# A change to a kernel

A Trainium2 kernel in raw Bass. Each change is traced through the code before it is run; then its result is given, and at the end why.

## The inputs

The reference program's inputs, by name, type and shape:

~~~text
x: float32 [8, 128, 256]
fside_S2_0: float32 [128]
ctx_2048: float32 [8, 128, 256]
L0_attn_W_q: float32 [256, 256]
L0_attn_W_kv: float32 [256, 256]
L0_attn_W_o: float32 [256, 256]
L0_xattn_k: float32 [16, 256]
L0_ffn_W1: float32 [8, 256, 512]
L0_ffn_b1: float32 [8, 512]
L0_ffn_W2: float32 [8, 512, 512]
L0_ffn_b2: float32 [8, 512]
L0_ffn_W3: float32 [8, 512, 256]
L0_ffn_b3: float32 [8, 256]
L0_ffn_Wg: float32 [256, 8]
L0_ffn_bg: float32 [8]
L1_attn_Wqa: float32 [256, 192]
L1_attn_Wqb: float32 [192, 2048]
L1_attn_Wkva: float32 [256, 128]
L1_attn_Wkvb: float32 [64, 3072]
L1_attn_Wo: float32 [2048, 256]
L1_xattn_wq: float32 [256, 256]
L1_xattn_bq: float32 [256]
L1_xattn_wkv: float32 [512, 256]
L1_xattn_bkv: float32 [512]
L1_xattn_wp: float32 [256, 256]
L1_xattn_bp: float32 [256]
L1_ffn_w_gate: float32 [1024, 256]
L1_ffn_w_up: float32 [1024, 256]
L1_ffn_w_down: float32 [256, 1024]
~~~

## The kernel

This version passes the check below. Parts that the changes do not touch are left out, as marked.

~~~python
from contextlib import ExitStack
import numpy as np
import concourse.bass as bass
from concourse import mybir
P = 128
NT = 8
D = 256
DC = D // P
NE = 8
FH = 512
FC = FH // P
CH = 8
# ... lines 13 to 63 left out
    parts["before"] = np.tile(np.tril(np.ones((NE, NE))).reshape(1, -1), (P, 1))
# ... lines 65 to 71 left out
def decoder_kernel(nc, a, out):
    with ExitStack() as ctx:
        named = {}
        def sem(name):
            if name not in named:
                named[name] = ctx.enter_context(nc.semaphore(name))
            return named[name]
        def sb(name, shape, dt=F32, scope=ctx):
            return scope.enter_context(nc.sbuf_tensor(name, shape, dt))
        bank = [ctx.enter_context(nc.psum_tensor(f"bank{k}", [P, 512], F32)) for k in range(8)]
        ncol = max(hi for _, hi in CONST_AT.values())
# ... lines 83 to 107 left out
        identb = sb("identb", [P, P], BF16)
# ... lines 109 to 113 left out
        be = sb("be", [P, 2, 2, FC])
# ... lines 115 to 297 left out
        def _(sp):
# ... lines 299 to 349 left out
            sp.wait_ge(sem("scattered"), 16 * 2 * NT)
# ... lines 351 to 389 left out
        def _(pool):
# ... lines 391 to 418 left out
            for h in range(HG):
                if h >= 2:
                    pool.wait_ge(sem("conv_psum"), 2 * (h - 1))
                for c in range(DC):
                    g = slice(CH * h, CH * h + CH)
                    nc.gpsimd.tensor_tensor(
                        kvp[:, h % 2, c, :].rearrange("p (b i j) -> p b i j", b=NT, i=CH),
                        xnT[:, c, :, g].unsqueeze(3).to_broadcast([P, NT, CH, CH]),
                        cxT[:, c, :, g].unsqueeze(2).to_broadcast([P, NT, CH, CH]),
# ... lines 428 to 432 left out
            for t in range(NT):
                for r in range(2):
                    pool.indirect_dma_start(xs[:, :], bass.IndirectOffsetOnAxis(ap=pos[:, r, t:t + 1], axis=0), xn[:, t, :], None).then_inc(sem("scattered"), 16)
# ... lines 436 to 440 left out
            def rope_q(i, u, g):
                v = qs[:, u, 4 * g:4 * g + 4, 64:128]
                pairs = v.rearrange("p h (f two) -> p h f two", two=2)
                cosb = cst["cos"].unsqueeze(1).to_broadcast([P, 4, 64])
                sinb = cst["sin"].rearrange("p (f two) -> p f two", two=2).unsqueeze(1).to_broadcast([P, 4, 32, 2])
# ... lines 446 to 452 left out
            def divide(i, j):
                u, hs = j // 4, slice(4 * (j % 4), 4 * (j % 4) + 4)
                pool.wait_ge(sem("r4_ready"), i * 8 + (j + 1))
                nc.gpsimd.tensor_tensor(sm[:, u, hs, :], sm[:, u, hs, :],
                                        rinv[:, u, hs].unsqueeze(2).to_broadcast([P, 4, P]), ALU.mult).then_inc(sem("p4_ready"), 1)
# ... lines 458 to 474 left out
            nc.gpsimd.tensor_tensor(x[:], x[:], bp5[:].unsqueeze(1).to_broadcast([P, NT, D]), ALU.add).then_inc(sem("prep5_pool"), 1)
# ... lines 476 to 480 left out
        def _(act):
# ... lines 482 to 522 left out
            nc.scalar.copy(identb[:], cst["ident"]).then_inc(sem("prep1_ready"), 1)
# ... lines 524 to 737 left out
            act.wait_ge(sem("xn_scaled"), 1)
            for t in range(SCALED_BY_VECTOR, NT):
                nc.scalar.activation(xn[:, t, :], xn[:, t, :], ACT.Copy, bias=ROUND, scale=xsc[:, 2, t:t + 1]).then_inc(sem("xn_scaled"), 1)
# ... lines 741 to 764 left out
        def _(dve):
# ... lines 766 to 785 left out
            def normalise(s, n, lo, hi):
# ... lines 787 to 794 left out
                for t in range(lo, hi):
                    nc.vector.tensor_scalar(xn[:, t, :], x[:, t, :], mv[:, t, 0:1], rs[:, t, 1:2], ALU.subtract, ALU.mult).then_inc(sem("xn_ready"), 1)
# ... lines 797 to 811 left out
            def unit_coefficients(t):
                dve.wait_ge(sem("qk_ready"), t + 1)
                for w in range(2):
                    v = qk[:, t, D * w:D * w + D].rearrange("p (a h k) -> p a h k", a=2, k=8)
                    r = rn[:, 1, 32 * t + 16 * w:32 * t + 16 * w + 16].unsqueeze(1).unsqueeze(3).to_broadcast([P, 2, 16, 8])
# ... lines 817 to 842 left out
            for k in range(4):
                two = slice(2 * k, 2 * k + 2)
                dve.wait_ge(sem("xn_ready"), NT + 2 * k + 2)
# ... lines 846 to 854 left out
            for h in range(HG):
                g = slice(CH * h, CH * h + CH)
                for lc in range(DC):
# ... lines 858 to 861 left out
                    nc.vector.tensor_tensor(yx[:, lc, :].rearrange("p (b j i) -> p b j i", b=NT, j=CH),
                                            bank[b][:].rearrange("p (b i j) -> p b j i", b=NT, i=CH),
                                            cxT[:, lc, :, g].unsqueeze(2).to_broadcast([P, NT, CH, CH]),
# ... lines 865 to 880 left out
            bg8 = bg[:].unsqueeze(1).to_broadcast([P, NT, NE])
            then(nc.vector.tensor_tensor(lg[:], bank[7][:, 0:64].rearrange("p (t e) -> p t e", e=NE), bg8, ALU.add))
            then(nc.vector.tensor_reduce(gm[:], lg[:], AX.X, ALU.max))
            nc.vector.tensor_tensor(lg[:], lg[:], gm[:].unsqueeze(2).to_broadcast([P, NT, NE]), ALU.subtract).then_inc(sem("route_ready"), 1)
# ... lines 885 to 887 left out
            then(nc.vector.tensor_tensor(gw[:], gw[:], gs[:, 1, :].unsqueeze(2).to_broadcast([P, NT, NE]), ALU.mult))
# ... lines 889 to 896 left out
            iota = cst["iota"][:, 0:NE].unsqueeze(1).to_broadcast([P, NT, NE])
            burst(nc.vector.tensor_tensor(pick[:, r], iota, topf[:, :, r:r + 1].to_broadcast([P, NT, NE]), ALU.is_equal) for r in range(2))
            nc.vector.tensor_tensor(sel[:], pick[:, 0], pick[:, 1], ALU.add).then_inc(sem("route_ready"), 1)
            burst(nc.vector.tensor_tensor(pickw[:, r], pick[:, r], top[:, :, r:r + 1].to_broadcast([P, NT, NE]), ALU.mult) for r in range(2))
# ... lines 901 to 904 left out
            count = bank[4][:, 64:128].rearrange("p (t e) -> p t e", e=NE)
            then(nc.vector.tensor_copy(pre[:, 1, :], count[:, 0, :]))
            for t in range(1, NT):
                then(nc.vector.tensor_tensor(pre[:, t + 1, :], pre[:, t, :], count[:, t, :], ALU.add))
# ... lines 909 to 911 left out
            then(nc.vector.tensor_tensor(tri[:], cst["before"].rearrange("p (e f) -> p e f", e=NE), tl[:, 0, :].unsqueeze(1).to_broadcast([P, NE, NE]), ALU.mult))
# ... lines 913 to 916 left out
            then(nc.vector.tensor_tensor(sel[:], sel[:], tl[:, 2, :].unsqueeze(1).to_broadcast([P, NT, NE]), ALU.add))
# ... lines 918 to 920 left out
            then(nc.vector.tensor_tensor(eidg[:], cst["iota"].unsqueeze(2).to_broadcast([P, 16, NE - 1]),
                                         tl[:, 1, 0:NE - 1].unsqueeze(1).to_broadcast([P, 16, NE - 1]), ALU.is_ge))
# ... lines 923 to 973 left out
            nc.vector.tensor_tensor(bkm[:], bk5[:].unsqueeze(2).to_broadcast([P, DC, 2]), cst["parity"].unsqueeze(1).to_broadcast([P, DC, 2]), ALU.mult).then_inc(sem("bkm_ready"), 1)
            for k in range(4):
                dve.wait_ge(sem("prep5_psum"), k + 1)
                nc.vector.tensor_tensor(vpad[:, 2 * k:2 * k + 2, :, 0:16], bank[VALUE_BANKS[k]][:].rearrange("p (t h d) -> p t h d", t=2, d=16),
                                        bv5[:].rearrange("p (h d) -> p h d", d=16).unsqueeze(1).to_broadcast([P, 2, H4, 16]), ALU.add).then_inc(sem("v5_ready"), 1)
# ... lines 979 to 992 left out
            def project_head(p):
                dve.wait_ge(sem("o_psum"), p + 1)
                heads = bank[1][:].rearrange("p (h d) -> p h d", h=H4)
                then(nc.vector.reciprocal(i5[:, p % 2, :].unsqueeze(2), heads[:, :, 16:17]))
                nc.vector.tensor_tensor(o5[:, p % 2, :].rearrange("p (h d) -> p h d", h=H4), heads[:, :, 0:16],
                                        i5[:, p % 2, :].unsqueeze(2).to_broadcast([P, H4, 16]), ALU.mult).then_inc(sem("o5_read"), 1)
# ... lines 999 to 1045 left out
            causal = cst["causal"].unsqueeze(1).to_broadcast([P, 4, P])
# ... lines 1047 to 1082 left out
            def quantise_x(s, low):
                dve.wait_ge(sem("xn_ready"), NT * s)
                then(nc.vector.tensor_reduce(xsc[:, 0, :], xn[:], AX.X, ALU.max, apply_absolute_value=True))
                scales(xsc[:, 1, :], xsc[:, 2, :], xsc[:, 0, :], s == 5)
                dve.sem_inc(sem("xn_scaled" if s == 6 else "scale5_ready"), 1)
                burst(nc.vector.tensor_scalar(xn[:, t, :], xn[:, t, :], xsc[:, 2, t:t + 1], ROUND, ALU.mult, ALU.add)
                      for t in range(SCALED_BY_VECTOR if s == 6 else NT))
                if s == 6:
                    dve.wait_ge(sem("xn_scaled"), 1 + NT - SCALED_BY_VECTOR)
# ... lines 1092 to 1120 left out
            dve.wait_ge(sem("prep5_pool"), 1)
            dve.wait_ge(sem("prep5_act"), 10)
            for p in range(NT + 2):
                if p < NT:
                    most(p)
                if p >= 2:
                    add_output5(p - 2)
                if 1 <= p <= NT:
                    project_head(p - 1)
                    project_rest(p - 1)
                if p == 2:
                    dve.wait_ge(sem("w6_psum"), 1)
                    then(nc.vector.tensor_scalar(fws[:, 2, :], bank[2][:, 0:3], 1.0 / (1024 * D), EPS, ALU.mult, ALU.add))
                    nc.vector.reciprocal(fws[:, 3, :], fws[:, 2, :]).then_inc(sem("w6_scale"), 1)
                if 4 <= p < 7:
                    ternary(p - 4)
            for t in range(NT - 2):
                stats(6, t)
            layernorm(6)
            quantise_x(6, -128.0)
            burst(nc.vector.tensor_scalar(fsg[:, :, w], xsc[:, 1, :], fws[:, 2, w:w + 1], None, ALU.mult) for w in range(2))
            xiT_copy(6)
            dve.sem_inc(sem("x6_added"), 2)
            def scales6(i, u):
                nc.vector.tensor_copy(fsn[:, u, :], fsg[:, bass.ds(i * 2 + u, 1), :].rearrange("p t w -> p (t w)")).then_inc(sem("fsn_ready"), 1)
            def gated(i, u):
                def step(n, ins):
                    ins.then_inc(sem("f_step"), 1)
                    dve.wait_ge(sem("f_step"), i * 10 + (5 * u + n))
                dve.wait_ge(sem("fsn_ready"), i * 2 + (u + 1))
                dve.wait_ge(sem("gu_psum"), i * 4 + (2 * u + 2))
                for k in range(2):
                    dve.wait_ge(sem("silu_ready"), i * 4 + (2 * u + k + 1))
                    ins = nc.vector.scalar_tensor_tensor(fh[:, u, 512 * k:512 * k + 512], bank[4 + k][:], fsn[:, u, 1:2], fg[:, u, 512 * k:512 * k + 512],
                                                         ALU.mult, ALU.mult)
                    step(k + 1, ins)
                step(3, nc.vector.tensor_reduce(fsd[:, u, 0:1], fh[:, u, :], AX.X, ALU.max, apply_absolute_value=True))
                step(4, nc.vector.tensor_scalar(fsd[:, u, 1:2], fsd[:, u, 0:1], 1.0 / 127.0, EPS, ALU.mult, ALU.add))
                nc.vector.reciprocal(fsd[:, u, 2:3], fsd[:, u, 1:2]).then_inc(sem("f_step"), 1)
            def quantised(i, u):
                dve.wait_ge(sem("fq_ready"), i * 2 + (u + 1))
                nc.vector.tensor_scalar(fsd[:, u, 3:4], fsd[:, u, 1:2], fws[:, 2, 2:3], None, ALU.mult).then_inc(sem("fq_step"), 1)
                nc.vector.tensor_scalar(fq[:, u, :], fq[:, u, :], -ROUND, 127.0, ALU.add, ALU.min).then_inc(sem("fq_step"), 1)
                dve.wait_ge(sem("fq_step"), i * 4 + (2 * u + 2))
                nc.vector.tensor_scalar(fhi[:, u, :], fq[:, u, :], -128.0, None, ALU.max).then_inc(sem("fhi_ready"), 1)
            def add_down(i, u):
                dve.wait_ge(sem("down_psum"), i * 2 + (u + 1))
                xt = x[:, bass.ds(i * 2 + u, 1), :].rearrange("p t d -> p (t d)")
                nc.vector.scalar_tensor_tensor(xt, bank[7][:, 0:D], fsd[:, u, 3:4], xt, ALU.mult, ALU.add).then_inc(sem("x6_added"), 1)
            last = NT // 2 - 1
            scales6(0, 0)
            scales6(0, 1)
            gated(0, 0)
            scales6(1, 0)
            gated(0, 1)
            quantised(0, 0)
            with dve.Fori(0, last - 1) as i:
                for u in range(2):
                    scales6(i + 1 + u, 1 - u)
                    gated(i + 1, u)
                    add_down(i, u)
                    quantised(i + u, 1 - u)
            scales6(last, 1)
            gated(last, 0)
            add_down(last - 1, 0)
            quantised(last - 1, 1)
            gated(last, 1)
            add_down(last - 1, 1)
            quantised(last, 0)
            quantised(last, 1)
            add_down(last, 0)
            add_down(last, 1)
# ... lines 1193 to 1198 stand in the diff
                        pe.wait_ge(sem("xn_ready"), NT * (s - 1) + 4 * half + 4)
                        for k in range(4):
                            last = nc.tensor.transpose(bank[2 * half + c][:, P * k:P * k + P], xn[:, 4 * half + k, P * c:P * c + P], ident)
                        last.then_inc(sem("xnT_psum"), 1)
            def all_xnT(s):
                pe.wait_ge(sem("xnT_act"), 2 * s)
                pe.wait_ge(sem("xnT_dve"), 2 * s)
            pe.wait_ge(sem("const_loaded"), 32)
            pe.wait_ge(sem("w1_loaded"), 48)
            for oc in range(DC):
                for dc in range(DC):
                    last = nc.tensor.transpose(bank[4][:, D * oc + P * dc:D * oc + P * dc + P], wo[:, dc, P * oc:P * oc + P], ident)
            last.then_inc(sem("prep1_psum"), 1)
            for ic in range(DC):
                for w, src in enumerate((wq, wkv)):
                    for oc in range(DC):
                        last = nc.tensor.matmul(bank[5 + ic][:, D * w:D * w + D], src[:, oc, P * ic:P * ic + P],
                                                cst["fourier"][:, D * oc:D * oc + D], start=(oc == 0), stop=(oc == DC - 1))
                last.then_inc(sem("prep1_psum"), 1)
            transposes(1)
            all_xnT(1)
            pe.wait_ge(sem("prep1_ready"), 3)
            for t in range(NT):
                if t >= 4:
                    pe.wait_ge(sem("qk_ready"), t - 3)
                for c in range(DC):
                    last = nc.tensor.matmul(bank[t % 4][:], xnT[:, c, t, :], toF[:, c, :], start=(c == 0), stop=(c == DC - 1))
                last.then_inc(sem("qk_psum"), 1)
            pe.wait_ge(sem("prep1_ready"), 1)
            for part in range(3):
                dst = (bank[7][:, 0:D], bank[7][:, D:2 * D], bank[4][:, 0:D])[part]
                for oc in range(DC):
                    last = nc.tensor.matmul(dst, cst["inverse"][:, 384 * oc + P * part:384 * oc + P * part + P], woT[:, oc, :],
                                            start=(oc == 0), stop=(oc == DC - 1))
                if part:
                    last.then_inc(sem("prep1_psum"), 1)
            pe.wait_ge(sem("prep1_ready"), 5)
            def attention_out(t):
                pe.wait_ge(sem("products_ready"), t + 1)
                if t >= 4:
                    pe.wait_ge(sem("x1_added"), t - 3)
                for j in range(4):
                    last = nc.tensor.matmul(bank[t % 4][:, 0:D], pr[:, t % 2, j, :], toO[:, min(j, 2), :], start=(j == 0), stop=(j == 3))
                last.then_inc(sem("attn_psum"), 1)
            for t in range(NT):
                b = bank[4 + t % 4]
                pe.wait_ge(sem("qkn_ready"), 2 * t + 2)
                if t >= 4:
                    pe.wait_ge(sem("kqT_ready"), t - 3)
                for part in range(2):
                    nc.tensor.matmul(b[:, P * part:P * part + P], qk[:, t, D + P * part:D + P * part + P], cst["upper"], start=True, stop=True)
                for part in range(2):
                    last = nc.tensor.transpose(b[:, D + P * part:D + P * part + P], qk[:, t, P * part:P * part + P], ident)
                last.then_inc(sem("kq_psum"), 1)
                if t >= 1:
                    attention_out(t - 1)
            attention_out(NT - 1)
            pe.wait_ge(sem("kqT_ready"), NT)
            pe.wait_ge(sem("s2_loaded"), 48)
            transposes(2)
            for k in range(4):
                pe.wait_ge(sem("wsk_ready"), k + 1)
                nc.tensor.matmul(bank[4 + k][:], cst["group8"], wsk[:, 2 * k:2 * k + 2, :].rearrange("p t d -> p (t d)"),
                                 start=True, stop=True).then_inc(sem("skip_psum"), 1)
            all_xnT(2)
            for h in range(HG):
                pe.wait_ge(sem("kvp_ready"), 2 * h + 2)
                if h >= 2:
                    pe.wait_ge(sem("yx_ready"), 2 * (h - 1))
                nc.tensor.matmul(bank[2 * (h % 2)][:], tap[:, h, 0:P], kvp[:, h % 2, 0, :], start=True, stop=True).then_inc(sem("conv_psum"), 1)
                nc.tensor.matmul(bank[2 * (h % 2) + 1][:], tap[:, h, P:2 * P], kvp[:, h % 2, 0, :], start=True, stop=False)
                nc.tensor.matmul(bank[2 * (h % 2) + 1][:], tap[:, h, 0:P], kvp[:, h % 2, 1, :], start=False, stop=True).then_inc(sem("conv_psum"), 1)
# ... lines 1271 to 1290 left out
            last.then_inc(sem("gate_psum"), 1)
            pe.wait_ge(sem("route_ready"), 3)
            for t in range(NT):
                last = nc.tensor.transpose(bank[5 + t // 4][0:NE, P * (t % 4):P * (t % 4) + P], comb[:, t, :], ident)
                if t % 4 == 3:
                    last.then_inc(sem("gate_psum"), 1)
            pe.wait_ge(sem("gate_act"), 4)
            for t in range(NT):
                last = nc.tensor.matmul(bank[t // 2][:, D * (t % 2):D * (t % 2) + D], combT[:, t, :], b3[:, :], start=True, stop=True)
                if t % 2:
                    last.then_inc(sem("gate_psum"), 1)
            pe.wait_ge(sem("w4p_loaded"), 80)
            for j in range(8):
                for k in range(2):
                    rows = slice(64 * k, 64 * k + 64)
                    last = nc.tensor.matmul(bank[5 + k][:, 64 * j:64 * j + 64], wqbT[rows, j, 0:P], wkT[rows, j, :], start=True, stop=True)
                    if j == 7:
                        last.then_inc(sem("prep4_psum"), 1)
            pe.wait_ge(sem("prep4_act"), 1)
            for j in range(8):
                for k in range(2):
                    rows = slice(64 * k, 64 * k + 64)
                    last = nc.tensor.matmul(bank[7 - 2 * k][rows, 64 * j:64 * j + 64], wqbT[rows, j, P:QL], wkT[rows, j, :], start=True, stop=True)
                    if j == 7:
                        last.then_inc(sem("prep4_psum"), 1)
            for k, b in enumerate((6, 7, 5, 6)):
                pe.wait_ge(sem("prep4_act"), k + 2)
                for j in range(2):
                    for odd in range(2):
                        h = 4 * k + 2 * j + odd
                        last = nc.tensor.matmul(bank[b][64 * odd:64 * odd + 64, D * j:D * j + D], wvT[:, h, :], (wo4a, wo4b)[h // 8][:, h % 8, :], start=True, stop=True)
                last.then_inc(sem("prep4_psum"), 1)
            pe.wait_ge(sem("prep4_act"), 8)
            pe.wait_ge(sem("b3_added"), 4)
            pe.wait_ge(sem("route_ready"), 5)
            def turn_rows(i, u):
                pe.wait_ge(sem(f"xg{u}_loaded"), i * 16 + 16)
                pe.wait_ge(sem("xgT_split"), i * 2 + (u + 1))
                for c in range(DC):
                    for b in range(2):
                        last = nc.tensor.transpose(bank[6][:, SLOTS * c + P * b:SLOTS * c + P * b + P], xg[:, u, b, P * c:P * c + P], ident)
                last.then_inc(sem("xgT_psum"), 1)
            def expert_weights(e, cols, chunks):
                return [wsp[:, bass.ds(e, 1), part, cols].rearrange("p e (c n) -> p (e c) n", c=chunks) for part in range(2)]
            passes = ((0, 0), (0, 1), (1, 0))
            def layer(n_layer, i, u, e):
                chunks, cols, inp = ((DC, W1, xgT[:, u]), (FC, W2, h1))[n_layer - 1]
                w = expert_weights(e, cols, chunks)
                for p in range(2):
                    n = i * 4 + (2 * u + p)
                    b = bank[2 * (n_layer - 1) + p]
                    pe.wait_ge(sem(f"h{n_layer}_f32"), n + 1)
                    for f in range(2 * p, 2 * p + 2):
                        for c in range(chunks):
                            if n_layer == 1:
                                pe.wait_ge(sem("xgT_split"), i * 2 + (u + 2))
                            elif f == 0:
                                pe.wait_ge(sem("h1_lo"), i * 4 + (2 * u + c // 2 + 1))
                            for a_, b_ in passes:
                                last = nc.tensor.matmul(b[:, SLOTS * (f % 2):SLOTS * (f % 2) + SLOTS], w[a_][:, c, P * f:P * f + P], inp[:, b_, c, :],
                                                        start=(c == 0 and a_ + b_ == 0), stop=(c == chunks - 1 and a_ == 1))
                    last.then_inc(sem(f"l{n_layer}_psum"), 1)
            def layer3(i, u, e):
                w = expert_weights(e, W3, FC)
                pe.wait_ge(sem("y_ready"), i * 2 + (u + 1))
                for b in range(2):
                    for c in range(FC):
                        if b == 0:
                            pe.wait_ge(sem("h2_lo"), i * 4 + (2 * u + c // 2 + 1 + CREDIT))
                        for a_, b_ in passes:
                            last = nc.tensor.matmul(bank[4 + u][:, D * b:D * b + D], h2[:, b_, c, P * b:P * b + P], w[a_][:, c, :],
                                                    start=(c == 0 and a_ + b_ == 0), stop=(c == FC - 1 and a_ == 1))
# ... lines 1363 to 1368 stand in the diff
            pe.wait_ge(sem("w_split_dve"), 6)
            layer(1, 0, 0, expert_of(0, 0))
            with pe.Fori(0, ET // 2 - 1) as i:
                for u in range(2):
                    e, e_next = expert_of(i, u), expert_of(i + u, 1 - u)
                    layer(2, i, u, e)
                    layer(1, i + u, 1 - u, e_next)
                    layer3(i, u, e)
                    turn_rows(i + 1, u)
            for j in range(ET - 3, ET):
                i, u = j // 2, j % 2
                e = expert_of(i, u)
                layer(2, i, u, e)
                if j + 1 < ET:
                    layer(1, i + u, 1 - u, expert_of(i + u, 1 - u))
                layer3(i, u, e)
                if j + 2 < ET:
                    turn_rows(i + 1, u)
            def values_of(k):
                for t in range(2 * k, 2 * k + 2):
                    for ic in range(DC):
                        last = nc.tensor.matmul(bank[VALUE_BANKS[k]][:, D * (t % 2):D * (t % 2) + D], cxT[:, ic, t, :], wkvT[:, ic, D:2 * D], start=(ic == 0), stop=(ic == DC - 1))
                last.then_inc(sem("prep5_psum"), 1)
            pe.wait_ge(sem("context5_loaded"), 48)
            pe.wait_ge(sem("cxT_loaded"), 32)
            for k in range(4):
                values_of(k)
            pe.wait_ge(sem("y_ready"), ET + CREDIT)
            for k in range(4):
                c, half = k // 2, k % 2
                if k:
                    pe.wait_ge(sem("v5_ready"), (1, 2, 4)[k - 1])
                for ic in range(DC):
                    last = nc.tensor.matmul(bank[KEY_BANKS[k]][:], wkvT[:, ic, P * c:P * c + P],
                                            cxT[:, ic, 4 * half:4 * half + 4, :].rearrange("p t s -> p (t s)"), start=(ic == 0), stop=(ic == DC - 1))
                last.then_inc(sem("prep5_psum"), 1)
            pe.wait_ge(sem("w4_loaded"), 48)
            pe.wait_ge(sem("wab_moved"), 1)
            def turn_pair(i):
                pe.wait_ge(sem("xn_ready"), 3 * NT + 2 * i + 2)
                for c in range(DC):
                    for k in range(2):
                        last = nc.tensor.transpose(bank[3 + i][:, 2 * P * c + P * k:2 * P * c + P * k + P], xn[:, 2 * i + k, P * c:P * c + P], ident)
                last.then_inc(sem("xnT_psum"), 1)
            def latents(i):
                two = bass.ds(i * 2, 2)
                for dst, w in ((bank[0][:, 0:2 * P], wqa[:, :, 0:P]), (bank[0][:, 2 * P:4 * P], wqa[:, :, P:2 * P])):
                    for c in range(DC):
                        last = nc.tensor.matmul(dst, w[:, c, :], xnT[:, c, two, :].rearrange("p t s -> p (t s)"), start=(c == 0), stop=(c == DC - 1))
                last.then_inc(sem("lat_psum"), 1)
            def key_latents(i, u):
                t = bass.ds(i * 2 + u, 1)
                for c in range(DC):
                    last = nc.tensor.matmul(bank[0][:, 0:P], wkva[:, c, :], xnT[:, c, t, :].rearrange("p t s -> p (t s)"), start=(c == 0), stop=(c == DC - 1))
                last.then_inc(sem("kv_psum"), 1)
            def turn_kv(i, u):
                pe.wait_ge(sem("kvT_ready"), i * 2 + (u + 1))
                nc.tensor.transpose(bank[0][:, P:2 * P], kvT[:, u, :], ident).then_inc(sem("kvn_psum"), 1)
            def turn_keys(i):
                pe.wait_ge(sem("kvr_ready"), i * 2 + 2)
                for u in range(2):
                    last = nc.tensor.transpose(bank[0][:, 2 * P + P * u:3 * P + P * u], kvr[:, u, :], ident)
                last.then_inc(sem("kT_psum"), 1)
            def four_heads(b):
                return b.rearrange("p (h w n) -> p h w n", h=4, w=2)
            def queries_low(i, j):
                u = j // 4
                if j == 0:
                    pe.wait_ge(sem("lat_copied"), i + 1)
                pe.wait_ge(sem("q4_copied"), i * 8 + (j + 2))
                for k in range(2):
                    a_, rows = 4 * (j % 4 // 2), slice(64 * k, 64 * k + 64)
# ... lines 1441 to 1460 left out
                pe.wait_ge(sem("s4_masked"), i * 8 + (4 * u + g + 1))
                for k in range(4):
                    last = nc.tensor.matmul(bank[5 + g % 2][:, P * k:P * k + P], qT[:, u, 4 * g + k, :], kT[:, u, :], start=True, stop=True)
                last.then_inc(sem("s4_psum"), 1)
            def turn_p(i, u, g):
                pe.wait_ge(sem("p4_ready"), i * 8 + (4 * u + g + 1))
                if u == 0:
                    pe.wait_ge(sem("qT_ready"), i * 8 + (g + 5))
                else:
                    pe.wait_ge(sem("pT_ready"), i * 8 + (4 * u + g + 1))
                for k in range(4):
                    last = nc.tensor.transpose(bank[3 + g % 2][:, P * k:P * k + P], sm[:, u, 4 * g + k, :], ident)
                last.then_inc(sem("pt4_psum"), 1)
            def values(i, u, after):
                pe.wait_ge(sem("x4_added"), i * 2 + (u + 1))
                if after is None:
                    pe.wait_ge(sem("oT_ready" if u else "kT_ready"), i * 4 + 2 if u else i + 1)
                elif u == 0:
                    pe.wait_ge(sem("lat_copied"), after + 1)
                else:
                    pe.wait_ge(sem("kvr_ready"), after * 2 + 1)
                pe.wait_ge(sem("pT_ready"), i * 8 + (4 * u + 6))
                pairs = pT[:, u].rearrange("p (j odd) s -> p odd j s", odd=2)
                for k in range(2):
                    for odd in range(2):
                        last = nc.tensor.matmul(bank[7 if k == 0 else 0][64 * odd:64 * odd + 64, :], kvr[:, u, 0:64], pairs[:, odd, 4 * k:4 * k + 4, :], start=True, stop=True)
                    last.then_inc(sem("pv_psum"), 1)
            def output(i, u, lo, hi):
                pe.wait_ge(sem("oT_ready"), i * 4 + (2 * u + 1 + (lo >= 4)))
                for j in range(lo, hi):
                    last = nc.tensor.matmul(bank[7][:, 0:D], oT[:, u, j, :], wvo[:, j, :], start=(j == 0), stop=(j == H4 // 2 - 1))
                if hi == H4 // 2:
                    last.then_inc(sem("out4_psum"), 1)
            def pair4(i, after):
                turn_q(i, 0, 0)
                turn_keys(i)
                turn_q(i, 0, 1)
                if after is not None:
                    pe.wait_ge(sem("kT_ready"), i + 1)
                    latents(after)
                for j in range(1, 8):
                    if j >= 2:
                        turn_q(i, j // 4, j % 4)
                    scores(i, (j - 1) // 4, (j - 1) % 4)
                    if after is not None:
                        if j % 2:
                            queries_low(after, j - 1)
                        queries_high(after, j - 1)
                    if j >= 4:
                        turn_p(i, 0, j - 4)
                scores(i, 1, 3)
                if after is not None:
                    queries_high(after, 7)
                turn_p(i, 1, 0)
                values(i, 0, after)
                turn_p(i, 1, 1)
                turn_p(i, 1, 2)
                if after is not None:
                    pe.wait_ge(sem("oT_ready"), i * 4 + 2)
                    key_latents(after, 0)
                turn_p(i, 1, 3)
                if after is not None:
                    turn_kv(after, 0)
                output(i, 0, 0, 4)
                output(i, 0, 4, 8)
                values(i, 1, after)
                output(i, 1, 0, 4)
                if after is not None:
                    pe.wait_ge(sem("oT_ready"), i * 4 + 4)
                    key_latents(after, 1)
                output(i, 1, 4, 6)
# ... lines 1532 to 1538 stand in the diff
            pe.wait_ge(sem("prep5_act"), 8)
            queries_low(0, 0)
            queries_high(0, 0)
            key_latents(0, 0)
            queries_high(0, 1)
            turn_kv(0, 0)
            queries_low(0, 2)
            queries_high(0, 2)
            turn_pair(2)
            queries_high(0, 3)
            queries_low(0, 4)
            queries_high(0, 4)
            pe.wait_ge(sem("kvr_ready"), 1)
            key_latents(0, 1)
            queries_high(0, 5)
            turn_pair(3)
            turn_kv(0, 1)
            queries_low(0, 6)
            queries_high(0, 6)
            queries_high(0, 7)
            pe.wait_ge(sem("xnT_act"), 10)
            for i in range(NT // 2):
                pair4(i, i + 1 if i + 1 < NT // 2 else None)
            x_done(pe, 4, NT - 1)
            pe.wait_ge(sem("w5_loaded"), 64)
            pe.wait_ge(sem("prep1_ready"), 6)
            def turn_x(s):
                pe.wait_ge(sem("xi_ready"), s - 4)
                for c in range(DC):
                    b16 = bank[c + (4 if s == 5 else 0)][:].bitcast(BF16)
                    for t in range(NT):
                        last = nc.tensor.transpose(b16[:, P * t:P * t + P], xi[:, t, P * c:P * c + P], identb[:])
                    last.then_inc(sem("xiT_psum"), 1)
            pe.wait_ge(sem("eqi_ready"), 1)
            b16 = bank[6][:].bitcast(BF16)
            for w in range(2):
                for ic in range(DC):
                    for oc in range(DC):
                        at = 512 * w + D * ic + P * oc
# ... lines 1578 to 1583 stand in the diff
                                 start=True, stop=True).then_inc(sem("prep5_psum"), 1)
            turn_x(5)
            pe.wait_ge(sem("xiT_ready"), 2)
            pe.wait_ge(sem("prep5_act"), 10)
            for k in range(4):
                half, c = k // 2, k % 2
                for ic in range(DC):
                    last = nc.tensor.matmul(bank[QUERY_BANKS[k]][:], ewT[:, 0, ic, P * c:P * c + P],
                                            xiT[:, ic, 4 * half:4 * half + 4, :].rearrange("p t s -> p (t s)"), start=(ic == 0), stop=(ic == DC - 1))
                last.then_inc(sem("prep5_psum"), 1)
            def queries_keys(p):
                pe.wait_ge(sem("prep5_act"), 14 if p < 4 else 16)
                if p == 0:
                    pe.wait_ge(sem("prep5_act"), 12)
                    pe.wait_ge(sem("v5_ready"), 4)
                if p >= 1:
                    pe.wait_ge(sem("n5_ready"), 4 * p)
                    pe.wait_ge(sem("nT_ready"), p)
                if p >= 2:
                    pe.wait_ge(sem("o5_read"), p - 1)
                if p >= 3:
                    pe.wait_ge(sem("ot_ready"), p - 2)
                for c in range(DC):
                    for r in range(4):
                        rows = slice(32 * r, 32 * r + 32)
                        last = nc.tensor.matmul(bank[r][:, D * c:D * c + D], q5T[rows, c, p, :], kx2[rows, c, p].rearrange("p a s -> p (a s)"), start=True, stop=True)
                        if c == DC - 1:
                            last.then_inc(sem("s5_psum"), 1)
            def turn_most(p):
                pe.wait_ge(sem("n5_ready"), 4 * p + 4)
                nc.tensor.transpose(bank[0][:, 0:P], n4[:, p % 2, :], ident).then_inc(sem("nT_psum"), 1)
            def keys_queries(p):
                pe.wait_ge(sem("nT_ready"), p + 1)
                if p == 0:
                    pe.wait_ge(sem("q5r_ready"), 4)
                if p >= 1:
                    pe.wait_ge(sem("oTs_ready"), p)
                if p >= 2:
                    pe.wait_ge(sem("oiT_ready"), p - 1)
                for j in range(4):
                    c, par = j // 2, j % 2
                    for r in range(4):
                        rows = slice(32 * r, 32 * r + 32)
                        nc.tensor.matmul(bank[4 + r][:, P * j:P * j + P], kx2[rows, c, p, par, :], q5T[rows, c, p, :], start=True, stop=False)
                    for r in range(4):
                        rows = slice(32 * r, 32 * r + 32)
                        last = nc.tensor.matmul(bank[4 + r][:, P * j:P * j + P], cst["spot"][rows, P * j:P * j + P], n4s[rows, p % 2, :], start=False, stop=True)
                        if j == 3:
                            last.then_inc(sem("sT5_psum"), 1)
            def values5(p):
                for rr in range(2):
                    pe.wait_ge(sem("exp5_ready"), 4 * p + 2 * rr + 2)
                    for c in range(DC):
                        for r in range(2 * rr, 2 * rr + 2):
                            for par in range(2):
                                h, group, slot = 8 * c + 2 * r + par, 2 * (r % 2) + par, 2 * c + rr
                                last = nc.tensor.matmul(bank[4][32 * group:32 * group + 32, P * slot:P * slot + P], vpad[:, p, h, :],
                                                        pT5[:, p % 2, r, 2 * c + par, :], start=True, stop=True)
                last.then_inc(sem("pv5_psum"), 1)
            def turn_heads(p):
                pe.wait_ge(sem("oTs_ready"), p + 1)
                for slot in range(4):
                    last = nc.tensor.transpose(bank[1][:, P * slot:P * slot + P], oTs[:, p % 2, P * slot:P * slot + P], ident)
                last.then_inc(sem("o_psum"), 1)
            def turn_o5(p):
                pe.wait_ge(sem("oi_ready"), p + 1)
                b16 = bank[5][:, 0:P].bitcast(BF16)
                for c in range(DC):
                    last = nc.tensor.transpose(b16[:, P * c:P * c + P], oi[:, p % 2, P * c:P * c + P], identb[:])
                last.then_inc(sem("oiT_psum"), 1)
            def output5(p):
                pe.wait_ge(sem("oiT_ready"), p + 1)
                for c in range(DC):
                    last = nc.tensor.matmul(bank[3][:, 0:D], oiT[:, p % 2, c, :], ewT[:, 1, c, :], start=(c == 0), stop=(c == DC - 1))
                last.then_inc(sem("out5_psum"), 1)
            queries_keys(0)
            for p in range(NT + 2):
                if p < NT:
                    turn_most(p)
                if p >= 2:
                    output5(p - 2)
                if 1 <= p <= NT:
                    turn_heads(p - 1)
                if p == 2:
                    pe.wait_ge(sem("w6_magnitudes"), 3)
                    nc.tensor.matmul(bank[2][:, 0:3], cst["ones"], fws[:, 0, :], start=True, stop=True).then_inc(sem("w6_psum"), 1)
                if p < NT:
                    keys_queries(p)
                if p == 2:
                    pe.wait_ge(sem("w6_scale"), 1)
                if p + 1 < NT:
                    queries_keys(p + 1)
                if p < NT:
                    values5(p)
                if 1 <= p <= NT:
                    turn_o5(p - 1)
            def turn_ternary(w):
                for ic in range(DC):
                    b16 = bank[2 + 2 * w + ic][:].bitcast(BF16)
                    for oc in range(8):
                        last = nc.tensor.transpose(b16[:, P * oc:P * oc + P], fi[:, w, D * oc + P * ic:D * oc + P * ic + P], identb[:])
                    last.then_inc(sem("w6T_psum"), 1)
            x_done(pe, 5, NT - 1)
            pe.wait_ge(sem("w6_ternary"), 3)
            turn_ternary(0)
            turn_ternary(1)
            for q in range(2):
                b16 = bank[6 + q][:].bitcast(BF16)
                for k in range(4):
# ... lines 1693 to 1698 stand in the diff
            def gate_up(i, u, before):
                for k in range(4):
                    if k == 2 and before is not None:
                        pe.wait_ge(sem("f_step"), before[0] * 10 + (5 * before[1] + 2))
                    for ic in range(DC):
                        last = nc.tensor.matmul(bank[2 * u + k if k < 2 else 2 + k][:], xiT[:, ic, bass.ds(i * 2 + u, 1), :].rearrange("p t s -> p (t s)"),
                                                fguT[:, ic, k // 2, 512 * (k % 2):512 * (k % 2) + 512], start=(ic == 0), stop=(ic == DC - 1))
                    if k % 2:
                        last.then_inc(sem("gu_psum"), 1)
            def down(i, u):
                pe.wait_ge(sem("fhi_ready"), i * 2 + (u + 1))
                b16 = bank[6][:].bitcast(BF16)
                for c in range(8):
                    last = nc.tensor.transpose(b16[:, P * c:P * c + P], fhi[:, u, P * c:P * c + P], identb[:])
                last.then_inc(sem("fhT_psum"), 1)
                pe.wait_ge(sem("fhT_ready"), i * 2 + (u + 1))
                pe.wait_ge(sem("x6_added"), i * 2 + (u + 2))
                for c in range(8):
                    last = nc.tensor.matmul(bank[7][:, 0:D], fhT[:, u, c, :], fdT[:, c, :], start=(c == 0), stop=(c == 7))
                last.then_inc(sem("down_psum"), 1)
            gate_up(0, 0, None)
            gate_up(0, 1, (0, 0))
            with pe.Fori(0, NT // 2 - 1) as i:
                for u in range(2):
                    gate_up(i + 1, u, (i + u, 1 - u))
                    down(i, u)
            for u in range(2):
                down(NT // 2 - 1, u)
    return nc
_INS = ['x', 'fside_S2_0', 'ctx_2048', 'L0_attn_W_q', 'L0_attn_W_kv', 'L0_attn_W_o', 'L0_ffn_W1', 'L0_ffn_b1',
        'L0_ffn_W2', 'L0_ffn_b2', 'L0_ffn_W3', 'L0_ffn_b3', 'L0_ffn_Wg', 'L0_ffn_bg',
        'L1_attn_Wqa', 'L1_attn_Wkva', 'L1_attn_Wo', 'L1_xattn_wq', 'L1_xattn_bq',
        'L1_xattn_bkv', 'L1_xattn_wp', 'L1_xattn_bp', 'L1_ffn_w_gate', 'L1_ffn_w_up', 'L1_ffn_w_down']
def kernel(**inputs):
    import concourse.bacc as _bacc
    from concourse import mybir as _mybir
    from concourse.bass_utils import run_bass_kernel_spmd as _run
    nc = _bacc.Bacc("TRN2", target_bir_lowering=False, num_devices=1)
    host = {name: np.ascontiguousarray(inputs[name]) for name in _INS}
    taps = inputs["L0_xattn_k"]
    padded = np.zeros((taps.shape[0], P + D), np.float32)
    padded[:, P:] = taps
    lag = P + np.arange(D)[None, :] - np.arange(P)[:, None]
    host["taps"] = np.ascontiguousarray(padded[:, lag].transpose(1, 0, 2).reshape(P, HG * D))
    host["wkvT"] = np.ascontiguousarray(inputs["L1_xattn_wkv"].T)
    wqa = inputs["L1_attn_Wqa"]
    host["L1_attn_Wqa"] = np.ascontiguousarray(np.concatenate([wqa, wqa[:, P:]], 1))
    by_half = lambda w: w.reshape(2, 2, 4, *w.shape[1:]).transpose(1, 0, 2, *range(3, w.ndim + 2)).reshape(2, 8, *w.shape[1:])
    wqb = by_half(inputs["L1_attn_Wqb"].reshape(QL, H4, P).transpose(1, 2, 0))
    wkvb = inputs["L1_attn_Wkvb"].reshape(64, H4, 192).transpose(1, 2, 0)
    wk = by_half(wkvb[:, 0:64])
    host["wqbT"] = np.ascontiguousarray(wqb[:, :, 0:64].transpose(0, 2, 1, 3).reshape(P, 8 * QL))
    host["wkT"] = np.ascontiguousarray(wk.transpose(0, 2, 1, 3).reshape(P, 8 * 64))
    host["wvT"] = np.ascontiguousarray(wkvb[:, 64:192].transpose(1, 0, 2).reshape(P, H4 * 64))
    rope = wqb[:, :, 64:P].transpose(3, 0, 1, 2)
    low = rope[P:QL].transpose(1, 0, 2, 3).reshape(P, 1, 8, 64)
    host["wqb_rope"] = np.ascontiguousarray(np.concatenate([rope[0:P], low], 1).reshape(P, 3 * 8 * 64))
    host["ctxT"] = np.ascontiguousarray(inputs["ctx_2048"].reshape(NT, P, DC, P).transpose(3, 2, 0, 1).reshape(P, DC * NT * P))
    host["consts"] = shape_constants()[0]
    arrays, args = {}, {}
    for name, v in host.items():
        arrays[f"in_{name}"] = v
        args[name] = nc.dram_tensor(f"in_{name}", v.shape, _mybir.dt.from_np(v.dtype), kind="ExternalInput").ap()
    out = nc.dram_tensor("out_0", (NT, P, D), F32, kind="ExternalOutput").ap()
    decoder_kernel(nc, args, out)
    r = _run(nc, [arrays], core_ids=[0])
    return r.results[0]["out_0"]
~~~

## The check

Each version is built for the chip and then run in the instruction-level simulator with its race detector on. The run must end, and the outputs must be finite and agree with the reference within bounds. A version can fail by a data race, a semaphore race, a deadlock, NaN or inf, wrong values, a read of memory that it has not written, or a refusal by the build. The simulator fills memory that was never written with NaN and refuses most reads of bytes that still belong to an earlier tile.

## Change 1, to the kernel above

~~~diff
--- before.py
+++ after.py
@@ -1193,6 +1193,9 @@
         @block.tensor
         def _(pe):
             ident = cst["ident"]
+            def keep_busy(b, count):
+                for _ in range(count):
+                    nc.tensor.matmul(bank[b][:], identb[:], identb[:].unsqueeze(1).to_broadcast([P, 4, P]), start=True, stop=True)
             def transposes(s):
                 for half in range(2):
                     for c in range(DC):
@@ -1363,6 +1366,8 @@
                 last.then_inc(sem("l3_psum"), 1)
             def expert_of(i, u):
                 return pe.value_load(eid[0:1, bass.ds(i * 2 + u, 1)], min_val=0, max_val=NE - 1)
+            pe.wait_ge(sem("scattered"), 16 * 14)
+            keep_busy(4, 14)
             turn_rows(0, 0)
             turn_rows(0, 1)
             pe.wait_ge(sem("w_split"), 10)
@@ -1532,7 +1537,9 @@
                 if after is not None:
                     turn_kv(after, 1)
                 output(i, 1, 6, 8)
+            keep_busy(0, 10)
             turn_pair(0)
+            keep_busy(0, 4)
             pe.wait_ge(sem("xnT_act"), 7)
             latents(0)
             turn_pair(1)
@@ -1578,6 +1585,8 @@
                         last = nc.tensor.transpose(b16[:, at:at + P], eqi[:, 2 * w + oc, P * ic:P * ic + P], identb[:])
             last.then_inc(sem("prep5_psum"), 1)
             nc.tensor.matmul(bank[7][:, 0:D], cst["ones"], ediag[:].rearrange("p k n -> p (k n)"), start=True, stop=True).then_inc(sem("prep5_psum"), 1)
+            pe.wait_ge(sem("xn_ready"), 5 * NT)
+            keep_busy(3, 14)
             pe.wait_ge(sem("sdiag_ready"), NT)
             for half in range(2):
                 nc.tensor.matmul(bank[half][:], cst["ones"], sdiag[:, 4 * half:4 * half + 4, :].rearrange("p t s -> p (t s)"),
@@ -1693,6 +1702,8 @@
                     for oc in range(DC):
                         last = nc.tensor.transpose(b16[:, D * k + P * oc:D * k + P * oc + P], fi[:, 2, 1024 * oc + P * (4 * q + k):1024 * oc + P * (4 * q + k) + P], identb[:])
                 last.then_inc(sem("w6T_psum"), 1)
+            pe.wait_ge(sem("xn_scaled"), 1)
+            keep_busy(7, 12)
             turn_x(6)
             pe.wait_ge(sem("w6T_ready"), 6)
             pe.wait_ge(sem("xiT_ready"), 4)
~~~

### Trace

1. Hunks in order.
   - New helper `keep_busy(b, count)`: `count` matmuls on PE, `identb` stationary, `identb` broadcast to [P,4,P] moving (512 columns), writing all of `bank[b]`.
   - Before `turn_rows(0, 0)`: PE waits `scattered` >= 16*14 = 224, then 14 matmuls into bank 4.
   - Around `turn_pair(0)`: 10, then 4, matmuls into bank 0.
   - After the `ediag` matmul: wait `xn_ready` >= 40, then 14 into bank 3.
   - Before `turn_x(6)`: wait `xn_scaled` >= 1, then 12 into bank 7.

2. Operand legality. `identb` is [128,128] bf16 in SBUF; the moving operand reads 4*128 = 512 columns; the output is 512 fp32 = 2 KiB, one bank. Each matmul has `start=True, stop=True`, so nothing accumulates. Legal.

3. Is `identb` written before the first new read? Its writer is `nc.scalar.copy(identb[:], cst["ident"]).then_inc(sem("prep1_ready"), 1)`. The old first read follows `prep1_ready` >= 6; the new one has only passed >= 5. Suspicion: the copy might be the sixth increment. But PE has also passed `gate_act` >= 4 and `prep4_act` >= 8, which by their names ACT increments in later phases, and the Trainium skill says ScalarE's queue is strict FIFO. Those incrementing lines are left out, so this closes as likely, not proved.

4. Wait on `scattered`. Pool issues, for t in 0..7 and r in 0..1, `indirect_dma_start(...).then_inc(sem("scattered"), 16)`: 16 DMAs, total 256, and no wait between them inside that loop. The existing waiter is `sp.wait_ge(sem("scattered"), 16 * 2 * NT)`, the full 256, which only all sixteen completions can give. The new waiter takes 224. Which increments make 224? DMAs 0..13 complete; or DMAs 2..15; or fifteen of them partly counted. The Trainium skill's DMA page says each engine posts its own +1, nothing orders DMAs across the sixteen engines, and a later DMA's increments can fill an earlier one's count. So different sets of increments can meet this wait. The count is also reached before the last two finish, so further increments are unordered with the wait.

5. Does that hurt data? `keep_busy(4, 14)` reads only `identb` and writes bank 4. The printed earlier reader of bank 4 is the DVE `count` copy and adds, which precede `pos`; any scatter needs `pos`. Layer 3 rewrites bank 4 with a start. No wrong data, but the semaphore condition is ambiguous regardless. Deadlock here? The scatters do not need `turn_rows`, so none appears.

6. Bank 0 near `turn_pair(0)`. Experts' bank 0 was read before `h1_lo`, which layer 2 awaited. Value banks are all read by `v5_ready` >= 4. `KEY_BANKS` is left out, so whether bank 0 holds an unread key is undecided. The second call is followed by `latents(0)`, which starts bank 0 anew on the same in-order PE.

7. Bank 3 before `sdiag`. Phase 4's bank 3 reads end with `pT_ready`: the last `values` awaits 3*8+4+6 = 34, all 32 plus a credit of 2. `xn_ready` 40 is reached by stage 5's normalisation; `quantise_x(5, ...)` itself waits `NT * s` = 40. Later bank 3 writers are PE. Closed.

8. Bank 7 before `turn_x(6)`. For q = 1, `b16 = bank[6 + q]` is bank 7, holding transposes of `fi`, signalled by `w6T_psum`. Their evacuation is awaited only at `pe.wait_ge(sem("w6T_ready"), 6)`, which stands after `turn_x(6)`. Does `xn_scaled` >= 1 cover it? Its first increment is `dve.sem_inc` inside `quantise_x(6, ...)`; no printed DVE line there copies bank 7 or waits on `w6T_ready`. The evacuating lines are left out, perhaps on ACT, and a hidden transitive chain through layernorm is possible. On the printed lines, overwriting bank 7 is unordered with its reader. The `xn_scaled` threshold itself is sound: ACT increments only after waiting for 1.

9. Weighing. Two faults stand: the partial wait on sixteen unordered DMA completions, earliest in the run and visible in full, and the unguarded overwrite of bank 7, later and dependent on hidden lines. The first is met on every schedule, since the ambiguity lies in the counts. The forecast is a semaphore race at `scattered`, with a data race on bank 7 as the second choice.

Verdict before the run: it fails with a semaphore race (chance of passing: 20 in 100).

### Result

The version failed with a semaphore race.

~~~text
SemaphoreRace: PE (I-3969) waits for semaphore $114 scattered >= 224, which can be met by Pool (I-346) (incremented it to 16), Pool (I-349) (incremented it to 32), Pool (I-352) (incremented it to 48), Pool (I-355) (incremented it to 64), Pool (I-358) (incremented it to 80), Pool (I-361) (incremented it to 96), Pool (I-364) (incremented it to 112), Pool (I-367) (incremented it to 128), Pool (I-370) (incremented it to 144), Pool (I-373) (incremented it to 160), Pool (I-376) (incremented it to 176), Pool (I-379) (incremented it to 192), Pool (I-382) (incremented it to 208), Pool (I-385) (incremented it to 224) and also by Pool (I-352) (incremented it to 48), Pool (I-355) (incremented it to 64), Pool (I-358) (incremented it to 80), Pool (I-361) (incremented it to 96), Pool (I-364) (incremented it to 112), Pool (I-367) (incremented it to 128), Pool (I-370) (incremented it to 144), Pool (I-373
~~~

## Trying a fix

Step 4 found it: PE (I-3969) wants 224 of the 256 that Pool's sixteen DMAs (I-346, I-349 onward) add to `scattered`; the message, cut off, lists two sets that give 224. Only 256 is unambiguous. Step 8's bank 7 overwrite is mended too.

~~~diff
--- before.py
+++ after.py
@@ -1367,5 +1367,5 @@
             def expert_of(i, u):
                 return pe.value_load(eid[0:1, bass.ds(i * 2 + u, 1)], min_val=0, max_val=NE - 1)
-            pe.wait_ge(sem("scattered"), 16 * 14)
+            pe.wait_ge(sem("scattered"), 16 * 2 * NT)
             keep_busy(4, 14)
             turn_rows(0, 0)
@@ -1704,5 +1704,5 @@
                 last.then_inc(sem("w6T_psum"), 1)
             pe.wait_ge(sem("xn_scaled"), 1)
-            keep_busy(7, 12)
+            keep_busy(0, 12)
             turn_x(6)
             pe.wait_ge(sem("w6T_ready"), 6)
~~~

256 needs all sixteen completions, the count SP already awaits, and no scatter needs `turn_rows`, so no deadlock follows. Bank 0 is free before `turn_x(6)`: its last write is `turn_most(7)`, whose reader PE awaited through `nT_ready` >= 8, and `turn_x(6)` rewrites it in order. The remaining risk is bank 0 before `turn_pair(0)`, where `KEY_BANKS` and its readers are left out, and the earlier first read of `identb`. Chance of passing: 73 in 100.

The patched version passed the check.

The passing run confirms that at 256 the `scattered` wait is unambiguous and causes no deadlock; the patched version was not run on a chip. This cures the fault and keeps all five `keep_busy` calls, but gives up starting `keep_busy(4, 14)` before the last two completions. Moving the last filler to bank 0 is a separate hunk, not tested alone: "bank 7 overwrite is mended" guesses at left-out lines, since step 8 showed only a doubt.

## Why change 1 failed

The rule comes from the message: a wait must not be satisfiable by different, unordered sets of increments. Before the change, the printed wait on `scattered` was SP's for the full total, which one set alone can give.

For a chip, likely only the checker objects: the matmuls behind this wait read `identb` and write bank 4, not the scattered rows, so the wait only times the filler, and 224 is always reached. Not run on a chip.

The trace in hindsight. Steps 4 and 9 decided it, and step 4's count holds. Step 3's doubt closes for the check: the patched version keeps the read of `identb` in `keep_busy(4, 14)` before `turn_rows(0, 0)`, and it passed. Step 6's doubt on bank 0 closes likewise, since both calls around `turn_pair(0)` stand. Step 8's doubt on bank 7 stays open: the patched version writes bank 0 there, and no run shows the bank 7 filler past the first failure.

To carry over. When a new wait uses a semaphore that several unordered DMAs increment, check that its threshold counts every increment except those ordered after the wait or after the increments that it counts. If it leaves out one that is ordered after neither, different sets of completions can meet it.
